# A change to a kernel

A Trainium2 kernel in raw Bass. Each change is traced through the code before it is run; then its result is given, and at the end why.

## The inputs

From the reference program:

~~~python
kernel_name = 'mk_perceiver_d2_seqx_r8_4eccc6'
~~~

The reference program's inputs, by name, type and shape:

~~~text
x: float32 [8, 32, 256]
ctx_2048: float32 [8, 512, 256]
mask_BxS2_bk0: bool [8, 512]
L0_attn_norm_w: float32 [256]
L0_attn_norm_b: float32 [256]
L0_attn_x_proj_w: float32 [256, 256]
L0_attn_dt_proj_w: float32 [256, 128]
L0_attn_dt_proj_b: float32 [256]
L0_attn_A_log: float32 [256, 64]
L0_attn_D_param: float32 [256]
L0_attn_out_proj_w: float32 [256, 256]
L0_ffn_gate_w: float32 [256, 64]
L0_ffn_bias: float32 [64]
L0_ffn_w_gate: float32 [64, 256, 96]
L0_ffn_w_up: float32 [64, 256, 96]
L0_ffn_w_down: float32 [64, 96, 256]
L0_ffn_ws_gate: float32 [256, 96]
L0_ffn_ws_up: float32 [256, 96]
L0_ffn_ws_down: float32 [96, 256]
L1_xattn_Wq: float32 [256, 256]
L1_xattn_bq: float32 [256]
L1_xattn_Wkv: float32 [256, 512]
L1_xattn_bkv: float32 [512]
L1_xattn_Wp: float32 [256, 256]
L1_xattn_bp: float32 [256]
L1_attn_W_in: float32 [1024, 256]
L1_attn_conv_w: float32 [512, 1, 4]
L1_attn_conv_b: float32 [512]
L1_attn_W_out: float32 [256, 512]
L1_attn_W_mlp1: float32 [1024, 256]
L1_attn_W_mlp2: float32 [256, 1024]
L1_ffn_gate_weight: float32 [16, 256]
L1_ffn_w_gate: float32 [16, 256, 176]
L1_ffn_w_up: float32 [16, 256, 176]
L1_ffn_w_down: float32 [16, 176, 256]
L1_ffn_ws_gate: float32 [256, 352]
L1_ffn_ws_up: float32 [256, 352]
L1_ffn_ws_down: float32 [352, 256]
~~~

## The kernel

This version passes the check below. Parts that the changes do not touch are left out, as marked.

~~~python
import concourse.bass as bass
from concourse import mybir
from contextlib import ExitStack
F32 = mybir.dt.float32
BF16 = mybir.dt.bfloat16
F16 = mybir.dt.float16
I32 = mybir.dt.int32
ALU = mybir.AluOpType
ACT = mybir.ActivationFunctionType
AX = mybir.AxisListType
ds = bass.ds
P = 128
B, L, D = 8, 32, 256
T = B * L
TC = T // P
KC = D // P
S = 512
NK = B * S
NKC = NK // P
LN_EPS = 1e-5
NEG = 1e30
ROUND = 12582912.0
N = 64
RANK = 128
# ... lines 25 to 35 left out
DC = 3
# ... lines 37 to 39 left out
RMAX = bass.bass_isa.ReduceOp.absmax
H, HD = 16, 16
INNER = 512
CONV = 4
MLP = 4 * D
class Steps:
    def __init__(self, eng, sem):
        self.eng, self.sem, self.n = eng, sem, 0
    def __call__(self, ins):
        self.n += 1
        ins.then_inc(self.sem, 1)
        self.eng.wait_ge(self.sem, self.n)
class LayerNorm:
    def __init__(self, nc, sb, sem, name):
        self.nc = nc
        self.stats = sb(name + "_stats", [P, TC, 6], F32)
        self.mv = sb(name + "_mean_var", [P, TC, 2], F32)
        self.ve = sb(name + "_var_eps", [P, TC], F32)
        self.std = sb(name + "_std", [P, TC], F32)
        self.rstd = sb(name + "_rstd", [P, TC], F32)
        self.var_ready = sem(name + "_var_ready")
        self.std_ready = sem(name + "_std_ready")
    def vector(self, dve, step, out, in_, done=None, each=None):
# ... lines 63 to 80 left out
        if each is not None:
            return
        if done is None:
            step(last)
        else:
            last.then_inc(done, 1)
    def scalar(self, act):
        act.wait_ge(self.var_ready, 1)
        self.nc.scalar.activation(self.std[:, :], self.ve[:, :], ACT.Sqrt).then_inc(self.std_ready, 1)
def transpose_tokens(nc, psum_bank, src, ident):
    out = psum_bank.rearrange("p (k t) -> p k t", k=KC)
    for t in range(TC):
        for k in range(KC):
            last = nc.tensor.transpose(out[:, k, t * P:(t + 1) * P], src[:, t, k * P:(k + 1) * P], ident[:, :])
    return last
def keep_warm(nc, g, bank, count, width=4):
    moving = g["onesb"][:, :].unsqueeze(1).to_broadcast([P, width, P])
    for _ in range(count):
        nc.tensor.matmul(bank[:, 0:width * P].rearrange("p (a b) -> p a b", a=width), g["identb"][:, :], moving,
                         start=True, stop=True)
def scope(nc):
    ctx = ExitStack()
    def sb(name, shape, dt=F32):
        return ctx.enter_context(nc.sbuf_tensor(name, shape, dt))
    def banks(name):
        return ctx.enter_context(nc.psum_tensor(name, [P, 8, 512], F32))
    def sem(name):
        return ctx.enter_context(nc.semaphore(name))
    return ctx, sb, banks, sem
def setup_stage(nc, d, g, sb, sem):
    g["x"] = sb("x_residual", [P, TC, D])
# ... lines 112 to 114 left out
    g["onesb"] = sb("ones_bf16", [P, P], BF16)
    g["before"] = sb("before_bf16", [P, P], BF16)
    g["zeros"] = sb("zeros", [P, P])
    g["w0_early"] = sb("w0_early", [P, 2, SLOT0])
# ... lines 119 to 123 left out
def xattn0_stage(nc, d, g):
    ctx, sb, banks, sem = scope(nc)
    x, ident, identb = g["x"], g["ident"], g["identb"]
    with ctx:
# ... lines 128 to 159 left out
        with nc.Block() as block:
            @block.sync
            def _(sp):
                sp.dma_start(x[:, :, :], d["x"].rearrange("(t p) c -> p t c", p=P)).then_inc(g["x_in"], 16)
                sp.dma_start(mask_i[:, :, :], d["mask"]).then_inc(mask_in, 16)
                for t in range(TC):
                    half = slice(t * NK // TC, (t + 1) * NK // TC)
                    sp.dma_start(ctxT[:, :, half], d["ctxT"][:, :, half]).then_inc(ctxT_in[t], 16)
                for t in range(TC):
                    half = slice(t * NKC // TC, (t + 1) * NKC // TC)
                    sp.dma_start(ctxk[:, half, :], d["ctx"][:, half, :]).then_inc(ctx_in[t], 16)
                sp.dma_start(g["shared0"][:, :], d["shared0"]).then_inc(g["shared_in"][0], 16)
                for s in range(2):
                    sp.dma_start(g["w0_early"][:, s, :], d["w0"][s]).then_inc(g["w0_in"][s], 16)
            @block.gpsimd
            def _(pool):
                for m in (ident, identb, g["zeros"]):
                    nc.gpsimd.memset(m[:, :], 0.0).then_inc(consts, 1)
                for m in (g["ones"], g["onesb"], g["before"]):
                    nc.gpsimd.memset(m[:, :], 1.0).then_inc(consts, 1)
                pool.wait_ge(consts, 6)
                for m in (ident, identb):
                    nc.gpsimd.affine_select(out=m[:, :], in_=m[:, :], compare_op=ALU.not_equal, fill=1.0, base=0,
                                            pattern=[[-1, P]], channel_multiplier=1).then_inc(consts, 1)
                nc.gpsimd.affine_select(out=g["before"][:, :], in_=g["before"][:, :], compare_op=ALU.is_gt, fill=0.0,
                                        base=0, pattern=[[1, P]], channel_multiplier=-1).then_inc(consts, 1)
                pool.wait_ge(consts, 9)
# ... lines 187 to 252 left out
def scan_stage(nc, d, g):
    ctx, sb, banks, sem = scope(nc)
    x, ident = g["x"], g["ident"]
    DCH = D // P
    NT = 4
    TILES = N // NT
    UN = 4
    EDGES = (0, 2 * NT, N // 2, 13 * NT, N)
    with ctx:
# ... lines 262 to 265 left out
        A = sb("b_A", [P, DCH, N])
# ... lines 267 to 325 left out
        def tiles_of(eng, body):
            for c in range(DCH):
                base = c * TILES
                with eng.Fori(0, TILES // UN - 1) as i:
                    for s in range(UN):
                        body(c, i * UN + s, i * UN + (base + s), s, True)
                for s in range(UN):
                    n = TILES - UN + s
                    body(c, n, base + n, s, s < UN - 2)
        def diagonal(eng, done, t, lo, hi):
            axes = [P, hi - lo, P]
            eng.tensor_tensor(bdiag[t][:, lo:hi, :], ident[:, :].unsqueeze(1).to_broadcast(axes),
                              bc[:, t, lo:hi].unsqueeze(2).to_broadcast(axes), ALU.mult).then_inc(done, 1)
        with nc.Block() as block:
            @block.sync
            def _(sp):
                for dst, name in ((xpT, "xprojT"), (dtwT, "dtwT"), (cols, "cols0"), (A, "A_log"), (outwT, "outwT")):
                    sp.dma_start(dst[:], d[name]).then_inc(w_in, 16)
                sp.wait_ge(cT_ready, 1)
                sp.dma_start(d["c_scratch"], cT[:, :]).then_inc(cT_stored, 16)
                sp.wait_ge(cT_stored, 16)
                src = d["c_scratch"].rearrange("(g n) t -> g (n t)", n=NT)
                for q in range(4):
                    part = slice(q * TILES // 4, (q + 1) * TILES // 4)
                    sp.dma_start(cb[:, part, :], src[part, :].partition_broadcast(P)).then_inc(cb_in, 16)
                    sp.wait_ge(cb_in, 16 * (q + 1))
            @block.gpsimd
            def _(pool):
# ... lines 354 to 362 left out
                def scale_by_c(c, n, m, s, more):
                    if c == 0 and s == 0:
                        pool.wait_ge(cb_in, n * (16 // UN) + 16)
                    pool.wait_ge(h_ready, m + (UN + 1))
                    hv = h[s][:, :].rearrange("p (t n q) -> p t n q", t=TC, n=NT)
                    cv = cb[:, ds(n, 1), :].rearrange("p o (n t q) -> p (o t) n q", t=TC, n=NT)
                    nc.gpsimd.tensor_tensor(hv, hv, cv, ALU.mult).then_inc(hc_ready, 1)
# ... lines 370 to 413 left out
                def scan(c, n, m, s, more):
                    dve.wait_ge(u_ready, m + 1)
                    dve.wait_ge(dA_ready, m * NT + NT)
                    dve.wait_ge(y_added, m + 1)
                    nc.vector.tensor_tensor_scan(h[s][:, :], dA[s % 2][:, :], ps[:, 2 * (s % 2):2 * (s % 2) + 2, :]
                                                 .rearrange("p a b -> p (a b)"), 0.0, ALU.mult, ALU.add).then_inc(h_ready, 1)
                def pair(c, n, m, s):
                    dve.wait_ge(hc_ready, m + 1)
                    hv = h[s][:, :].rearrange("p (t n q) -> p t n q", t=TC, n=NT)
                    nc.vector.tensor_tensor(hv[:, :, 0:NT // 2], hv[:, :, 0:NT // 2], hv[:, :, NT // 2:NT],
                                            ALU.add).then_inc(pair_ready, 1)
                def scan_ahead(c, n, m, s, more):
                    if more:
                        scan(c, n + 1, m + 1, (s + 1) % UN, True)
                    pair(c, n, m, s)
# ... lines 429 to 467 left out
                def decay(c, n, m, s, more):
                    act.wait_ge(h_ready, m + (UN - 1))
                    out = dA[s % 2][:, :].rearrange("p (t n b l) -> p t n b l", t=TC, n=NT, l=L)
                    src = dtT[:, c, :].rearrange("p (t b l) -> p t b l", t=TC, l=L)[:, :, :, 1:L]
                    for j in range(NT):
                        nc.scalar.activation(out[:, :, j, :, 1:L], src, ACT.Exp,
                                             scale=A[:, c, ds(n * NT + j, 1)]).then_inc(dA_ready, 1)
                tiles_of(act, decay)
            @block.tensor
            def _(pe):
# ... lines 478 to 511 left out
                def drive(c, n, m, s):
                    for t in range(TC):
                        last = nc.tensor.matmul(ps[:, 2 * (s % 2) + t, :], dtx[:, t, c * P:(c + 1) * P],
                                                bdiag[t][:, ds(n * NT, NT), :], start=True, stop=True)
                    last.then_inc(u_ready, 1)
                def sum_states(c, n, m, s, more):
                    if more:
                        pe.wait_ge(h_ready, m + (UN + 1))
                        nxt = c, n + 2
                        if isinstance(n, int) and n + 2 >= TILES:
                            nxt = c + 1, n + 2 - TILES
                        drive(*nxt, m + 2, s)
# ... lines 524 to 554 left out
class Moe:
    def __init__(self, name, groups, per, width, shared, unroll):
        self.name, self.groups, self.per, self.width = name, groups, per, width
        self.shared, self.unroll = shared, unroll
    def parts(self, w, width):
        n = KC * width
        return (w[:, 0:n].rearrange("p (k f) -> p k f", k=KC), w[:, n:2 * n].rearrange("p (k f) -> p k f", k=KC),
                w[:, 2 * n:].rearrange("p (c m) -> p c m", m=D))
MOE0 = Moe("c", NG0, EPG0, W0, F0, 4)
MOE1 = Moe("f", NG1, EPG1, W1, W1, 1)
def row_chunks(width):
    return [(c, min(P, width - c * P)) for c in range(-(-width // P))]
def route0(nc, dve, step, r, sem_logits, sem_sel, sem_count, g):
    dve.wait_ge(sem_logits, 1)
# ... lines 569 to 597 left out
def route1_logits(nc, dve, step, r, sem_max):
    dve.wait_ge(r.logits_ready, 1)
    step(nc.vector.tensor_reduce(r.nmax[:, :], r.logits_psum, AX.X, ALU.max, negate=True))
    step(nc.vector.tensor_tensor(r.scores[:, :, :], r.logits_psum,
                                 r.nmax[:, :].unsqueeze(2).to_broadcast([P, TC, E1]), ALU.add))
    nc.vector.tensor_copy(r.logit[:, :, :], r.scores[:, :, :]).then_inc(sem_max, 1)
def route1(nc, dve, step, r, sem_exp, g):
    dve.wait_ge(sem_exp, 1)
    step(nc.vector.tensor_reduce(r.sum[:, :], r.scores[:, :, :], AX.X, ALU.add))
    step(nc.vector.reciprocal(r.sum[:, :], r.sum[:, :]))
    step(nc.vector.tensor_tensor(r.ext[:, :, 0:E1], r.scores[:, :, :],
                                 r.sum[:, :].unsqueeze(2).to_broadcast([P, TC, E1]), ALU.mult))
    for t in range(TC):
        step(nc.vector.max(r.top[:, t, :], r.ext[:, t, :]))
        step(nc.vector.match_replace(r.rep[:, t, :], r.top[:, t, :], r.ext[:, t, :], -1.0))
    step(nc.vector.tensor_tensor(r.sel[:, :, :], r.rep[:, :, 0:E1], r.ext[:, :, 0:E1], ALU.not_equal))
    step(nc.vector.tensor_tensor(r.w[:, :, :], r.sel[:, :, :], r.ext[:, :, 0:E1], ALU.mult))
class Space:
    pass
def moe_stage(nc, d, g, moe):
# ... lines 618 to 622 left out
    W, UN = moe.width, moe.unroll
    rc = row_chunks(W)
    rc_shared = row_chunks(moe.shared)
    with ctx:
# ... lines 627 to 659 left out
        GU = [[ps[:, 2 * t + u, :] for u in range(2)] for t in range(TC)]
        AT = [ps[:, 4 + t, :] for t in range(TC)]
        ACC = [ps[:, 6 + t, 0:D] for t in range(TC)]
# ... lines 663 to 686 left out
        def half_steps(eng, body):
            rounds = moe.groups // UN
            with eng.Fori(0, rounds - 1) as i:
                for s in range(UN):
                    for t in range(TC):
                        body(i * UN + s, s, t, i * (2 * UN) + (2 + 2 * s + t), i, False)
            for s in range(UN):
                grp = (rounds - 1) * UN + s
                for t in range(TC):
                    body(grp, s, t, 2 + 2 * grp + t, rounds - 1, s == UN - 1)
        with nc.Block() as block:
            @block.sync
            def _(sp):
                sp.dma_start(gate_w[:, :, :], d[f"gate{nm}"]).then_inc(small_in, 16)
                if first:
                    sp.dma_start(r.bias[:, :], d["bias0"]).then_inc(small_in, 16)
                    for s in range(2, UN):
                        sp.dma_start(slots[s], d["w0"][s]).then_inc(g["w0_in"][s], 16)
                    with sp.Fori(0, moe.groups // UN - 1) as i:
                        for s in range(UN):
                            sp.wait_ge(down_done, i * (2 * UN) + (4 + 2 * s))
                            sp.dma_start(slots[s].unsqueeze(1), d["w0"][ds(i * UN + (UN + s), 1), :, :]
                                         .rearrange("o p f -> p o f")).then_inc(g["w0_in"][s], 16)
            @block.gpsimd
            def _(pool):
                nc.gpsimd.memset(r.ext[:, :, experts:], NEG).then_inc(pads_ready, 1)
                if first:
                    nc.gpsimd.memset(r.gext[:, :, G0:], NEG).then_inc(pads_ready, 1)
                    for spent in g["spent"]:
                        pool.sem_clear(spent)
# ... lines 717 to 733 left out
                def weigh(grp, s, t, q, i, end):
                    dve.wait_ge(silu_ready, q + 1)
                    nc.vector.tensor_tensor(prod[t][:, :], silu[t][:, :], GU[t][1][:, 0:W], ALU.mult).then_inc(prod_ready, 1)
                    dve.wait_ge(prod_ready, q - 1)
                    dve.wait_ge(aT_psum, q - 1)
                    wv = r.w[:, t, ds(grp * moe.per, moe.per)].unsqueeze(2).to_broadcast([P, moe.per, W // moe.per])
                    nc.vector.tensor_tensor(a[t][:, :].rearrange("p (e f) -> p e f", e=moe.per),
                                            prod[t][:, :].rearrange("p (e f) -> p e f", e=moe.per), wv,
                                            ALU.mult).then_inc(a_ready, 1)
# ... lines 743 to 747 left out
            def _(act):
# ... lines 749 to 763 left out
                def copy_aT(t, q, rows):
                    act.wait_ge(aT_psum, q + 1)
                    av = AT[t].rearrange("p (c m) -> p c m", m=P)
                    full = [c for c, k in rows if k == P]
                    if full:
                        last = nc.scalar.activation(aT[t][:, 0:len(full), :], av[:, 0:len(full), :], ACT.Copy)
                    if len(full) < len(rows):
                        c, k = rows[-1]
                        last = nc.scalar.activation(aT[t][0:k, c, :], av[0:k, c, :], ACT.Copy)
                    last.then_inc(aT_ready, 1)
                def silu_of(t, q):
                    act.wait_ge(gu_ready, q + 1)
                    nc.scalar.activation(silu[t][:, :], GU[t][0][:, 0:W], ACT.Silu).then_inc(silu_ready, 1)
# ... lines 777 to 779 left out
                def half(grp, s, t, q, i, end):
                    act.wait_ge(down_done, q - 1)
                    copy_aT(t, q, rc)
                    if not end:
                        silu_of(t, q + 2)
                half_steps(act, half)
            @block.tensor
            def _(pe):
# ... lines 788 to 797 left out
                def gate_up(t, parts, width):
                    for u in range(2):
                        for k in range(KC):
                            last = nc.tensor.matmul(GU[t][u][:, 0:width], xnT[:, k, t * P:(t + 1) * P], parts[u][:, k, :],
                                                    start=(k == 0), stop=(k == KC - 1))
                    last.then_inc(gu_ready, 1)
                def turn(t, q, rows):
                    pe.wait_ge(a_ready, q + 1)
                    for c, k in rows:
                        last = nc.tensor.transpose(AT[t][0:k, c * P:(c + 1) * P], a[t][:, c * P:c * P + k], ident[:, :])
                    last.then_inc(aT_psum, 1)
                def down(t, q, rows, parts, start, stop):
                    pe.wait_ge(aT_ready, q + 1)
                    for c, k in rows:
                        last = nc.tensor.matmul(ACC[t], aT[t][0:k, c, :], parts[2][0:k, c, :], start=(start and c == 0),
                                                stop=(stop and c == rows[-1][0]), skip_group_check=True)
                    last.then_inc(down_done, 1)
                def weights(grp, s):
                    if first:
                        return moe.parts(slots[s], W)
                    return [v.rearrange("p o k f -> p (o k) f") for v in (
                        g["w1"][:, ds(grp, 1), 0:KC * W].rearrange("p o (k f) -> p o k f", k=KC),
                        g["w1"][:, ds(grp, 1), KC * W:2 * KC * W].rearrange("p o (k f) -> p o k f", k=KC),
                        g["w1"][:, ds(grp, 1), 2 * KC * W:].rearrange("p o (k f) -> p o k f", k=DC))]
                def arrived(s, rnd):
                    if first:
                        pe.wait_ge(g["w0_in"][s], rnd * 16 + 16)
# ... lines 825 to 837 left out
                if first:
                    pe.wait_ge(sel_ready, 1)
                    for t in range(TC):
                        if t:
                            nc.tensor.matmul(r.count_psum[:, t, :], g["onesb"][:, :], r.selb[:, 0, :], start=True, stop=False)
                        last = nc.tensor.matmul(r.count_psum[:, t, :], g["before"][:, :], r.selb[:, t, :],
                                                start=(t == 0), stop=True)
                    last.then_inc(count_ready, 1)
                def half(grp, s, t, q, i, end):
                    turn(t, q, rc)
                    if not end:
                        if t == 0:
                            arrived((s + 1) % UN, i + (1 if s == UN - 1 else 0))
                        gate_up(t, weights(grp + 1, (s + 1) % UN), W)
                    down(t, q, rc, weights(grp, s), False, end)
                half_steps(pe, half)
K_PARTS = 3
KPS = 2
def layer1_memory(nc, d, g, sb, sem):
    g["v"] = sb("v", [P, NKC, D])
    g["vam"] = sb("v_absmax", [P, D])
    g["qs"] = sb("qs", [P, TC, H, 100], BF16)
    g["kT_stored"] = [sem(f"kT_stored{s}") for s in range(2)]
    g["w_inT"] = sb("w_inT", [P, KC, 2 * INNER])
    g["w_inT_in"] = sem("w_inT_in")
def layer1_experts(nc, d, g, sb, sem):
    g["w1"] = sb("w1", [P, NG1, SLOT1])
    g["shared1"] = sb("shared1", [P, SLOT1])
    g["w1_in"] = sem("w1_in")
PRODUCTS = ((0, 0), (0, 1), (0, 2), (1, 0), (1, 1), (2, 0))
QROWS = len(PRODUCTS) * HD
def quantize_queries(nc, step, src, scaled, out, rest, s, rs, absmax, qs, done):
# ... lines 870 to 877 left out
    def columns(part):
        by_row = qs[:, :, :, 0:QROWS].rearrange("p t h (e j) -> p (t h) e j", j=len(PRODUCTS))
        return [by_row[:, :, :, j] for j, (pq, _) in enumerate(PRODUCTS) if pq == part]
    def part_to(src_, part):
        for c in columns(part):
            step(nc.vector.tensor_copy(c, src_))
        return columns(part)[0]
    p0 = part_to(q3, 0)
    step(nc.vector.tensor_tensor(r3, q3, p0, ALU.subtract))
# ... lines 887 to 889 left out
def kv_stage(nc, d, g):
    ctx, sb, banks, sem = scope(nc)
    x, ident, identb = g["x"], g["ident"], g["identb"]
    STEPS = NKC // KPS
    KEYS = KPS * P
    with ctx:
# ... lines 896 to 943 left out
        CH = 5
        def all_steps(eng, body):
            for s in range(2):
                body(s, s, 0, True)
            with eng.Fori(1, STEPS // 2 - 1) as i:
                for s in range(2):
                    body(i * 2 + s, s, i, True)
            for s in range(2):
                body(STEPS - 2 + s, s, STEPS // 2 - 1, False)
        def psum_kv(s, part):
            return ps[:, 2 * s + part, :].rearrange("p (c n) -> p c n", n=D)
        psT = [ps[:, 4 + 2 * s:6 + 2 * s, :].rearrange("p a b -> p (a b)").bitcast(BF16)[:, 0:K_PARTS * KC * KEYS]
               .rearrange("p (q n) -> p q n", n=KEYS) for s in range(2)]
        with nc.Block() as block:
# ... lines 958 to 964 left out
                def load(m, s, i, more):
                    if more:
                        ahead = m * KEYS + 2 * KEYS
                        if not isinstance(m, int):
                            ahead = sp.snap(ahead)
                        sp.wait_ge(kv_psum, m + 1)
                        sp.dma_start(cT[s][:, :, :], d["ctxT"][:, :, ds(ahead, KEYS)]).then_inc(cT_in[s], 16)
                all_steps(sp, load)
            @block.vector
            def _(dve):
# ... lines 975 to 985 left out
                def copy_turned(m, s, i):
                    dve.wait_ge(kT_psum, m + 3)
                    dve.wait_ge(kT_ready, m + 2)
                    dve.wait_ge(kT_stored[s], i * 16 + 16)
                    nc.vector.tensor_copy(kT[s][:, :, :], psT[s]).then_inc(kT_ready, 1)
                def quantize_keys(m, s, i, more):
# ... lines 992 to 1005 left out
                    nc.vector.tensor_tensor(kq[s][:, :, :].rearrange("p c (h e) -> p (c h) e", e=HD), i3,
                                            sc[:, :].unsqueeze(2).to_broadcast([P, KPS * H, HD]), ALU.mult).then_inc(kq_ready, 1)
                    if isinstance(m, int) and m == STEPS - 1:
                        dve.wait_ge(part2_ready, m)
                        dve.wait_ge(part0_ready, m + 1)
# ... lines 1011 to 1028 left out
            def _(pool):
# ... lines 1030 to 1036 left out
                def split(m, s, i, more):
                    if isinstance(m, int) and m == STEPS - 1:
                        return
                    pool.wait_ge(part0_ready, m + 1)
                    nc.gpsimd.tensor_tensor(rest[s][:, :, :], kq[s][:, :, :], parts[s][:, 0], ALU.subtract).then_inc(rest_ready, 1)
                    pool.wait_ge(part1_ready, m + 1)
                    nc.gpsimd.tensor_tensor(parts[s][:, 2], rest[s][:, :, :], parts[s][:, 1], ALU.subtract).then_inc(part2_ready, 1)
                all_steps(pool, split)
            @block.scalar
            def _(act):
# ... lines 1047 to 1064 left out
                def copy_values(m, s):
                    act.wait_ge(kv_psum, m + 1)
                    nc.scalar.activation(v[:, ds(m * KPS, KPS), :], psum_kv(s, 1), ACT.Copy).then_inc(v_read, 1)
                def copy_turned(m, s, i):
                    act.wait_ge(kT_psum, m + 3)
                    act.wait_ge(kT_stored[s], i * 16 + 16)
                    nc.scalar.activation(kT[s][:, :, :], psT[s], ACT.Copy).then_inc(kT_ready, 1)
                def store(m, s):
                    act.wait_ge(kT_ready, m + 3)
                    act.dma_start(g["kT_store"][:, :, ds(m * KEYS, KEYS)], kT[s][:, :, :]).then_inc(kT_stored[s], 16)
                def split(m, s, i, more):
# ... lines 1076 to 1078 left out
                    if more or s == 0:
                        copy_values(m + 1, 1 - s)
                    before = not (isinstance(m, int) and m == 0)
                    final = isinstance(m, int) and m == STEPS - 1
                    if before and not final:
                        copy_turned(m - 1, 1 - s, i - 1 + s)
                    act.wait_ge(rest_ready, m + 3)
                    nc.scalar.activation(parts[s][:, 1], rest[s][:, :, :], ACT.Copy).then_inc(part1_ready, 1)
                    if before:
                        store(m - 1, 1 - s)
                for s in range(2):
                    act.sem_inc(kT_stored[s], 16)
                copy_values(0, 0)
                all_steps(act, split)
                store(STEPS - 1, 1)
                act.wait_ge(v_read, STEPS + 2)
            @block.tensor
            def _(pe):
                pe.sem_inc(kT_psum, 2)
                keep_warm(nc, g, ps[:, 7, :], 10)
                pe.wait_ge(xn_ready, 1)
                transpose_tokens(nc, ps[:, 4, :], xn, ident).then_inc(xnT_psum, 1)
                pe.wait_ge(xnT_ready, 1)
                pe.wait_ge(w_in, 48)
                for t in range(TC):
                    for k in range(KC):
                        last = nc.tensor.matmul(ps[:, 5, t * D:(t + 1) * D], xnT[:, k, t * P:(t + 1) * P], wq[:, k, :],
                                                start=(k == 0), stop=(k == KC - 1))
                last.then_inc(q_psum, 1)
                def project(m, s, i):
                    pe.wait_ge(cT_in[s], i * 16 + 16)
                    pe.wait_ge(k_read, m + 1)
                    pe.wait_ge(v_read, m + 1)
                    for part in range(2):
                        cols = slice(part * D, (part + 1) * D)
                        for j in range(KPS):
                            for k in range(KC):
                                nc.tensor.matmul(psum_kv(s, part)[:, j, :], cT[s][:, k, j * P:(j + 1) * P], wkv[:, k, cols],
                                                 start=(k == 0), stop=False)
                            last = nc.tensor.matmul(psum_kv(s, part)[:, j, :], g["onesb"][0:K_PARTS * 32, :],
                                                    bias_rows[:, cols], start=False, stop=True)
                    last.then_inc(kv_psum, 1)
                def turn(m, s, i, more):
                    if more:
                        project(m + 2, s, i + 1)
                    else:
                        pe.wait_ge(k_read, STEPS + 1)
                        keep_warm(nc, g, ps[:, 0, :], 12 if s == 0 else 6)
                    pe.wait_ge(part2_ready, m + 1)
                    pe.wait_ge(kT_ready, m + 1)
                    for q in range(K_PARTS):
                        for k in range(KC):
                            for j in range(KPS):
                                last = nc.tensor.transpose(psT[s][:, q * KC + k, j * P:(j + 1) * P],
                                                           parts[s][:, q, j, k * P:(k + 1) * P], identb[:, :])
                    last.then_inc(kT_psum, 1)
                pe.wait_ge(bias_ready, 3 * K_PARTS)
                for s in range(2):
                    project(s, s, 0)
                all_steps(pe, turn)
LOG255 = 5.541263545158426
HALF_ULP_ONE = 1024.0
def xattn1_stage(nc, d, g):
    ctx, sb, banks, sem = scope(nc)
    x, ident, identb = g["x"], g["ident"], g["identb"]
    QT = 4
    QUARTER = NK // QT
    CPQ = QUARTER // P
    APH = TC * QT
    HPB = 4
    LOADED = 16 * len(PRODUCTS)
    BY_DMA = (0,)
    BY_PE = tuple(j for j in range(APH) if j // QT not in BY_DMA)
    EVEN = tuple(j for j in BY_PE if j % 2 == 0)
    ODD = tuple(j for j in BY_PE if j % 2 == 1)
    RING = tuple(j for j in BY_PE if j < 2) + ("values",) + tuple(j for j in BY_PE if j >= 2)
    TURN_BANK = 6
    with ctx:
        wp = sb("d_wp", [P, KC, D])
        bp = sb("d_bp", [P, D])
        spent = g["w0_early"][:, :, :].rearrange("p s f -> p (s f)")
        qs = g["qs"]
        qT = sb("d_qT", [P, H, T], BF16)
        kst = [sb(f"d_kst{s}", [QROWS, NK], BF16) for s in range(2)]
        ident16 = sb("d_ident_f16", [P, P], F16)
        nm = sb("d_nmax", [P, TC, H, QT])
        zp = sb("d_zpart", [P, TC, H, QT])
        mb = sb("d_mm_log255", [P, TC, H, QT])
        log255 = sb("d_log255", [P, QT])
        rz = sb("d_rz", [P, TC, H])
        dm = sb("d_dm", [P, TC, H, QT])
        lift = [sb(f"d_lift{t}", [P, QT]) for t in range(TC)]
        e = [sb(f"d_e{j}", [P, QUARTER])[:, :] for j in range(4)] \
            + [spent[:, j * QUARTER:(j + 1) * QUARTER] for j in range(4)]
        r = [sb(f"d_rounded{t}", [P, NK], F16) for t in range(TC)]
        pT = [sb(f"d_probsT{s}", [P, TC, NKC, P], F16) for s in range(2)]
        unlift = sb("d_minus_1024", [P, P], F16)
        vall = sb("d_v_absmax", [P, D])
        sv = sb("d_v_scale", [P, D])
        rsv = sb("d_v_rscale", [P, D])
        vhf = [sb(f"d_vh_scaled{s}", [P, NKC, HD]) for s in range(2)]
        vh = [sb(f"d_vh{s}", [P, NKC, HD], F16) for s in range(2)]
        o = sb("d_o", [P, TC, D])
        oT = sb("d_oT", [P, KC, T])
        ps = banks("d_psum")
        flat = ps[:, :, :].rearrange("p a b -> p (a b)")
        flatb = flat.bitcast(BF16)
        chain = sem("d_dve_chain")
        w_in = sem("d_w_in")
        k_in = [sem(f"d_k_in{s}") for s in range(2)]
        ident_ready = sem("d_ident_ready")
        qT_psum = sem("d_qT_psum")
        qTa_ready = sem("d_qTa_ready")
        qTv_ready = sem("d_qTv_ready")
        scores_ready = sem("d_scores_ready")
        nm_ready = sem("d_nm_ready")
        mb_ready = sem("d_mb_ready")
        e_ready = sem("d_e_ready")
        lift_ready = sem("d_lift_ready")
        r_ready = sem("d_r_ready")
        turn_psum = sem("d_turn_psum")
        turned_in = [sem(f"d_turned_in{t}") for t in range(TC)]
        even_copied = sem("d_even_copied")
        odd_copied = sem("d_odd_copied")
        av_done = sem("d_av_done")
        vall_ready = sem("d_vall_ready")
        rsv_ready = sem("d_rsv_ready")
        vhf_ready = sem("d_vhf_ready")
        vh_ready = sem("d_vh_ready")
        o_ready = sem("d_o_ready")
        dm_ready = sem("d_dm_ready")
        de_ready = sem("d_de_ready")
        o_scaled = sem("d_o_scaled")
        oT_psum = sem("d_oT_psum")
        oT_ready = sem("d_oT_ready")
        out_psum = sem("d_out_psum")
        def rounds(body):
            for m in range(H + 2):
                body(m)
        def quarter(m, j):
            slot = (m * APH + j) % 3
            return flat[:, slot * QUARTER:(slot + 1) * QUARTER]
        def turn_bank(m, use):
            return TURN_BANK + (m * len(RING) + RING.index(use)) % 2
        def turn_tile(m, j):
            return ps[:, turn_bank(m, j), :].bitcast(F16)
        def head_cols(h):
            return slice(h * HD, (h + 1) * HD)
        def tile_of(a, j):
            t, f = j // QT, j % QT
            return a[t][:, f * QUARTER:(f + 1) * QUARTER]
        with nc.Block() as block:
            @block.sync
            def _(sp):
# ... lines 1233 to 1235 left out
                def load_keys(row, s):
                    for j, (_, pk) in enumerate(PRODUCTS):
                        sp.dma_start(kst[s][j:QROWS:len(PRODUCTS), :], parts[pk, row:row + HD, :]).then_inc(k_in[s], 16)
                for s in range(2):
                    load_keys(s * HD, s)
# ... lines 1241 to 1243 left out
                def turn_unit(m, t):
                    sp.wait_ge(r_ready, m * APH + (t + 1) * QT)
                    if m >= 2:
                        sp.wait_ge(av_done, m + 1)
                    sp.dma_start_transpose(pT[m % 2][:, t, :, :], r[t][:, :]).then_inc(turned_in[t], 16)
                for m in range(H):
                    if 0 in BY_DMA:
                        turn_unit(m, 0)
                    if m + 2 < H:
                        sp.wait_ge(scores_ready, m * APH + APH)
                        load_keys((m + 2) * HD, m % 2)
                    if 1 in BY_DMA:
                        turn_unit(m, 1)
            @block.gpsimd
            def _(pool):
# ... lines 1259 to 1261 left out
                def scale_values(m, s):
                    cols = slice(m * HD, (m + 1) * HD)
                    if m >= 2:
                        pool.wait_ge(vh_ready, m - 1)
                    nc.gpsimd.tensor_tensor(vhf[s][:, :, :], g["v"][:, :, cols],
                                            rsv[:, cols].unsqueeze(1).to_broadcast([P, NKC, HD]), ALU.mult).then_inc(vhf_ready, 1)
                def round_head(m, s):
                    scale_values(m, s)
                    for j in range(APH):
                        t, f = j // QT, j % QT
                        pool.wait_ge(lift_ready, m * TC + (t + 1))
                        pool.wait_ge(e_ready, m * APH + (j + 1))
                        if m >= 1 and j in BY_PE:
                            pool.wait_ge(turn_psum, (m - 1) * len(BY_PE) + BY_PE.index(j) + 1)
                        elif m >= 1 and f == 0:
                            pool.wait_ge(turned_in[t], m * 16)
                        nc.gpsimd.tensor_scalar(tile_of(r, j), e[j], lift[t][:, f:f + 1], HALF_ULP_ONE, ALU.mult,
                                                ALU.add).then_inc(r_ready, 1)
# ... lines 1280 to 1282 left out
            def _(dve):
# ... lines 1284 to 1292 left out
                def value_scale():
                    dve.wait_ge(vall_ready, 1)
                    step(nc.vector.tensor_scalar(sv[:, :], vall[:, :], 1.0 / 127.0, 1e-8, ALU.mult, ALU.max))
                    nc.vector.reciprocal(rsv[:, :], sv[:, :]).then_inc(rsv_ready, 1)
                def search(m, j):
                    t, f = j // QT, j % QT
                    dve.wait_ge(scores_ready, m * APH + (j + 1))
                    nc.vector.tensor_reduce(nm[:, t, m:m + 1, f:f + 1], quarter(m, j).unsqueeze(1), AX.X, ALU.max,
                                            negate=True).then_inc(nm_ready, 1)
                    if f == QT - 1:
                        dve.wait_ge(nm_ready, m * APH + (j + 1))
                        nc.vector.tensor_tensor_scan(mb[:, t, m, :], nm[:, t, m, :], log255[:, :], NEG, ALU.min,
                                                     ALU.add).then_inc(mb_ready, 1)
                def copy_even(m, j):
                    t, f = j // QT, j % QT
                    dve.wait_ge(turn_psum, m * len(BY_PE) + (BY_PE.index(j) + 1 - len(BY_PE)))
                    if 3 <= m < H + 2:
                        dve.wait_ge(av_done, m)
                    nc.vector.tensor_scalar(pT[1 - m % 2][:, t, f * CPQ:(f + 1) * CPQ, :].rearrange("p c q -> p (c q)"),
                                            turn_tile(m, j), -HALF_ULP_ONE, None, ALU.add).then_inc(even_copied, 1)
                def finish(m):
                    dve.wait_ge(av_done, m + 1)
                    nc.vector.tensor_copy(o[:, :, head_cols(m - 2)], ps[:, turn_bank(m, "values"), 0:TC * HD]
                                          .rearrange("p (t e) -> p t e", t=TC)).then_inc(o_ready, 1)
                def round_values(m):
                    s = m % 2
                    dve.wait_ge(vhf_ready, m + 1)
                    if 2 <= m < H:
                        dve.wait_ge(av_done, m + 1)
                    nc.vector.tensor_scalar(vh[s][:, :, :], vhf[s][:, :, :], ROUND, ROUND, ALU.add, ALU.subtract)\
                      .then_inc(vh_ready, 1)
                def vector_head(m):
                    for j in range(APH):
                        if m < H:
                            search(m, j)
                        if m == 0 and j == 2:
                            value_scale()
                        if j in EVEN and 1 <= m < H + 1:
                            copy_even(m, j)
                        if j == 2 and 2 <= m < H + 2:
                            finish(m)
                        if j == 5 and m < H:
                            round_values(m)
                rounds(vector_head)
# ... lines 1337 to 1342 left out
                step(nc.vector.reciprocal(rz[:, :, :], rz[:, :, :]))
                dve.wait_ge(o_ready, H)
                o4 = o[:, :, :].rearrange("p t (h e) -> p t h e", e=HD)
                step(nc.vector.tensor_tensor(o4, o4, rz[:, :, :].unsqueeze(3).to_broadcast([P, TC, H, HD]), ALU.mult))
                nc.vector.tensor_tensor(o[:, :, :], o[:, :, :], sv[:, :].unsqueeze(1).to_broadcast([P, TC, D]),
                                        ALU.mult).then_inc(o_scaled, 1)
                dve.wait_ge(w_in, 32)
                step(nc.vector.tensor_tensor(x[:, :, :], x[:, :, :], bp[:, :].unsqueeze(1).to_broadcast([P, TC, D]), ALU.add))
                dve.wait_ge(out_psum, 1)
                step(nc.vector.tensor_tensor(x[:, :, :], x[:, :, :], ps[:, 1, :].rearrange("p (t c) -> p t c", t=TC), ALU.add))
            @block.scalar
            def _(act):
                act.preload_act_table(ACT.Exp)
                for b in (0, 2):
                    act.wait_ge(qT_psum, b + 1)
                    nc.scalar.activation(qT[0:QROWS, b * HPB:(b + 1) * HPB, :],
                                         flatb[0:QROWS, b * HPB * T:(b + 1) * HPB * T]
                                         .rearrange("p (h t) -> p h t", h=HPB), ACT.Copy).then_inc(qTa_ready, 1)
                def exps(m, j):
                    t, f = j // QT, j % QT
                    act.wait_ge(nm_ready, m * APH + (j + 1))
                    if 1 <= m < H:
                        act.wait_ge(r_ready, m * APH + (j + 1 - APH))
                    nc.scalar.activation(e[j].unsqueeze(1), quarter(m, j).unsqueeze(1), ACT.Exp, bias=nm[:, t, m:m + 1, f],
                                         accum_out=zp[:, t, m:m + 1, f]).then_inc(e_ready, 1)
                    if f == QT - 1:
                        act.wait_ge(mb_ready, m * TC + (t + 1))
                        nc.scalar.activation(lift[t][:, :].unsqueeze(1), nm[:, t, m:m + 1, :], ACT.Exp, scale=-1.0,
                                             bias=mb[:, t, m:m + 1, QT - 1]).then_inc(lift_ready, 1)
                def copy_odd(m, j):
                    t, f = j // QT, j % QT
                    act.wait_ge(turn_psum, m * len(BY_PE) + (BY_PE.index(j) + 1 - len(BY_PE)))
                    if 3 <= m < H + 2:
                        act.wait_ge(av_done, m)
                    nc.scalar.activation(pT[1 - m % 2][:, t, f * CPQ:(f + 1) * CPQ, :].rearrange("p c q -> p (c q)"),
                                         turn_tile(m, j), ACT.Copy, bias=-HALF_ULP_ONE).then_inc(odd_copied, 1)
                def scalar_head(m):
                    for j in range(APH):
                        if j in ODD and 1 <= m < H + 1:
                            copy_odd(m, j)
                        if m < H:
                            exps(m, j)
                rounds(scalar_head)
                act.wait_ge(dm_ready, 1)
                nc.scalar.activation(dm[:, :, :, :], dm[:, :, :, :], ACT.Exp).then_inc(de_ready, 1)
                act.wait_ge(oT_psum, 1)
                nc.scalar.activation(oT[:, :, :], ps[:, 0, :].rearrange("p (k t) -> p k t", k=KC),
                                     ACT.Copy).then_inc(oT_ready, 1)
            @block.tensor
            def _(pe):
                for hd in range(H):
                    for t in range(TC):
                        q = hd * TC + t
                        last = nc.tensor.transpose(flatb[0:QROWS, q * P:(q + 1) * P], qs[:, t, hd, 0:QROWS], identb[:, :])
                    if hd % HPB == HPB - 1:
                        last.then_inc(qT_psum, 1)
                pe.sem_inc(av_done, 2)
                pe.wait_ge(qTa_ready, 2)
                pe.wait_ge(qTv_ready, 2)
                pe.wait_ge(ident_ready, 2)
                def scores(m, j):
                    t, f = j // QT, j % QT
                    if j == 0:
                        pe.wait_ge(k_in[m % 2], (m // 2 + 1) * LOADED)
                    if 1 <= m < H or j >= 3:
                        pe.wait_ge(e_ready, m * APH + (j - 2))
                    for b in range(QUARTER // 512):
                        at = f * QUARTER + b * 512
                        last = nc.tensor.matmul(quarter(m, j)[:, b * 512:(b + 1) * 512], qT[0:QROWS, m:m + 1, t * P:(t + 1) * P],
                                                kst[m % 2][0:QROWS, at:at + 512], start=True, stop=True)
                    last.then_inc(scores_ready, 1)
                def bank_free(m, use):
                    at, back = RING.index(use) - 2, 0
                    while at < 0:
                        at, back = at + len(RING), back + 1
                    before = RING[at]
                    if before == "values":
                        if 2 + back <= m:
                            pe.wait_ge(o_ready, m - (1 + back))
                    elif 1 + back <= m <= H + back:
                        copied, some = ((even_copied, EVEN), (odd_copied, ODD))[before % 2]
                        pe.wait_ge(copied, m * len(some) + (some.index(before) + 1 - (1 + back) * len(some)))
                def turn(m, j):
                    pe.wait_ge(r_ready, m * APH + (j + 1 - APH))
                    bank_free(m, j)
                    for b in range(CPQ):
                        last = nc.tensor.transpose(turn_tile(m, j)[:, b * P:(b + 1) * P], tile_of(r, j)[:, b * P:(b + 1) * P],
                                                   ident16[:, :])
                    last.then_inc(turn_psum, 1)
                def values(m, t):
                    out = ps[:, turn_bank(m, "values"), t * HD:(t + 1) * HD]
                    if t == 0:
                        bank_free(m, "values")
                        pe.wait_ge(vh_ready, m - 1)
                    if t in BY_DMA:
                        pe.wait_ge(turned_in[t], m * 16 - 16)
                    else:
                        pe.wait_ge(even_copied, m * len(EVEN) - len(EVEN))
                        pe.wait_ge(odd_copied, m * len(ODD) - len(ODD))
                    for b in range(NKC):
                        last = nc.tensor.matmul(out, pT[m % 2][:, t, b, :], vh[m % 2][:, b, :], start=(b == 0),
                                                stop=(b == NKC - 1 and t not in BY_DMA))
                        if t in BY_DMA:
                            last = nc.tensor.matmul(out, unlift[:, :], vh[m % 2][:, b, :], start=False, stop=(b == NKC - 1))
                    if t == TC - 1:
                        last.then_inc(av_done, 1)
                def tensor_head(m):
                    for j in range(APH):
                        if m < H:
                            scores(m, j)
                        if j == 2 and 2 <= m < H + 2:
                            values(m, 1)
                        if j in BY_PE and 1 <= m < H + 1:
                            turn(m, j)
                        if j == 1 and 2 <= m < H + 2:
                            values(m, 0)
                rounds(tensor_head)
                keep_warm(nc, g, ps[:, 2, :], 3)
                pe.wait_ge(o_scaled, 1)
                transpose_tokens(nc, ps[:, 0, :], o, ident).then_inc(oT_psum, 1)
                keep_warm(nc, g, ps[:, 2, :], 2)
                pe.wait_ge(oT_ready, 1)
                for t in range(TC):
                    for k in range(KC):
                        last = nc.tensor.matmul(ps[:, 1, t * D:(t + 1) * D], oT[:, k, t * P:(t + 1) * P], wp[:, k, :],
                                                start=(k == 0), stop=(k == KC - 1))
                last.then_inc(out_psum, 1)
def rms_norm(nc, dve, step, out, in_, ss, root_ready, count, done):
    dve.wait_ge(root_ready, count)
    step(nc.vector.tensor_scalar(ss[:, :, 1], ss[:, :, 1], 1e-12, None, ALU.max))
    step(nc.vector.reciprocal(ss[:, :, 1], ss[:, :, 1]))
    step(nc.vector.tensor_scalar(ss[:, :, 1], ss[:, :, 1], D ** 0.5, None, ALU.mult))
    nc.vector.tensor_tensor(out[:, :, :], in_[:, :, :], ss[:, :, 1:2].to_broadcast([P, TC, D]), ALU.mult).then_inc(done, 1)
def conv_stage(nc, d, g):
    ctx, sb, banks, sem = scope(nc)
    x, ident = g["x"], g["ident"]
    EC = INNER // P
    MC = MLP // P
    with ctx:
        w_in = g["w_inT"]
        w_out = sb("e_w_outT", [P, EC, D])
        mlp1 = sb("e_mlp1T", [P, KC, MLP])
        mlp2 = sb("e_mlp2T", [P, MC, D])
        conv = sb("e_conv", [P, EC, CONV + 1])
        y = sb("e_y", [P, TC, D])
        y1 = sb("e_y1", [P, TC, D])
        hn = sb("e_hn", [P, TC, D])
        sq = sb("e_sq", [P, TC, D])
        ss = sb("e_ss", [P, TC, 2])
        hT = sb("e_hT", [P, KC, T])
        h2T = sb("e_h2T", [P, KC, T])
        xc = sb("e_xc", [P, EC, T])
# ... lines 1495 to 1517 left out
        def xz(c):
            return ps[:, c // 2, (c % 2) * T:(c % 2 + 1) * T]
        with nc.Block() as block:
            @block.sync
            def _(sp):
                for dst, name in ((conv, "conv"), (w_out, "w_outT"), (mlp1, "mlp1T"), (mlp2, "mlp2T")):
                    sp.dma_start(dst[:], d[name]).then_inc(weights_in, 16)
                sp.dma_start(g["shared1"][:, :], d["shared1"]).then_inc(g["shared_in"][1], 16)
                for grp in range(NG1):
                    sp.dma_start(g["w1"][:, grp, :], d["w1"][grp]).then_inc(g["w1_in"], 16)
# ... lines 1528 to 1533 left out
                def gate(c):
                    dve.wait_ge(sx_ready, c + 1)
                    dve.wait_ge(sz_ready, EC // 2)
                    nc.vector.tensor_tensor(gy[:, c, :], sx[:, c, :], sz[:, c, :], ALU.mult).then_inc(gy_ready, 1)
# ... lines 1538 to 1566 left out
                def root(in_, count):
                    for t in range(TC):
                        act.wait_ge(y_ready, (count - 1) * TC + t + 1)
                        nc.scalar.activation(sq[:, t, :], in_[:, t, :], ACT.Square, accum_out=ss[:, t, 0:1]).then_inc(ss_ready, 1)
                    act.wait_ge(ss_ready, count * TC)
                    nc.scalar.activation(ss[:, :, 1], ss[:, :, 0], ACT.Sqrt).then_inc(root_ready, 1)
                def copy_hT(dst, count):
                    act.wait_ge(hT_psum, count)
                    nc.scalar.activation(dst[:, :, :], ps[:, 6 + count - 1, :].rearrange("p (k t) -> p k t", k=KC),
                                         ACT.Copy).then_inc(hT_ready, 1)
# ... lines 1577 to 1629 left out
def store_stage(nc, d, g):
    ctx, sb, banks, sem = scope(nc)
    with ctx:
        out_done = sem("out_done")
        with nc.Block() as block:
            @block.sync
            def _(sp):
                sp.dma_start(d["out"].rearrange("(t p) c -> p t c", p=P), g["x"][:, :, :]).then_inc(out_done, 16)
                sp.wait_ge(out_done, 16)
# ... lines 1639 to 1653 left out
def kernel(**inputs):
# ... lines 1655 to 1657 left out
    def rows(a):
        return np.ascontiguousarray(np.broadcast_to(a.reshape(1, -1), (P, a.size)))
    def chunks(a):
        return np.ascontiguousarray(a.reshape(-1, P, a.shape[-1]).transpose(1, 0, 2))
    i = {k: np.asarray(v) for k, v in inputs.items()}
    ctxt = i["ctx_2048"].reshape(NK, D)
# ... lines 1664 to 1671 left out
    def by_channel(*rows_):
        return np.ascontiguousarray(np.stack([r.reshape(KC, P) for r in rows_]).transpose(2, 0, 1))
    arrays |= {
        "xprojT": chunks(np.ascontiguousarray(i["L0_attn_x_proj_w"].T)),
# ... lines 1676 to 1680 left out
    def groups(name, experts, per, f):
        n = experts // per
        gate, up = (i[name + w].reshape(n, per, KC, P, f).transpose(0, 3, 2, 1, 4).reshape(n, P, KC * per * f)
                    for w in ("gate", "up"))
        down = i[name + "down"].reshape(n, per * f, D)
        rows_ = -(-per * f // P) * P
        down = np.concatenate([down, np.zeros((n, rows_ - per * f, D), down.dtype)], axis=1)
        down = down.reshape(n, rows_ // P, P, D).transpose(0, 2, 1, 3).reshape(n, P, -1)
        return np.ascontiguousarray(np.concatenate([gate, up, down], axis=2))
    def shared(name):
        f = i[name + "gate"].shape[1]
        one = {name + w: i[name + w][None] for w in ("gate", "up", "down")}
        i.update(one)
        return groups(name, 1, 1, f)[0]
    arrays |= {
        "w_inT": chunks(np.ascontiguousarray(i["L1_attn_W_in"].T)),
# ... lines 1697 to 1716 left out
    d = {n: nc.dram_tensor(f"in_{n}", a.shape, mybir.dt.from_np(a.dtype), kind="ExternalInput").ap()
         for n, a in arrays.items()}
    d["out"] = nc.dram_tensor("out", (T, D), F32, kind="ExternalOutput").ap()
    d["c_scratch"] = nc.dram_tensor("c_scratch", (N, T), F32).ap()
    d["kT_scratch"] = nc.dram_tensor("kT_scratch", (3, D, NK), BF16).ap()
    build(nc, d)
    r = run_bass_kernel_spmd(nc, [{f"in_{n}": a for n, a in arrays.items()}], core_ids=[0])
    return r.results[0]["out"].reshape(B, L, D)
~~~

## The check

Each version is built for the chip and then run in the instruction-level simulator with its race detector on. The run must end, and the outputs must be finite and agree with the reference within bounds. A version can fail by a data race, a semaphore race, a deadlock, NaN or inf, wrong values, a read of memory that it has not written, or a refusal by the build. The simulator fills memory that was never written with NaN and refuses most reads of bytes that still belong to an earlier tile.

## Change 1, to the kernel above

~~~diff
--- before.py
+++ after.py
@@ -1147,7 +1147,7 @@
     APH = TC * QT
     HPB = 4
     LOADED = 16 * len(PRODUCTS)
-    BY_DMA = (0,)
+    BY_DMA = ()
     BY_PE = tuple(j for j in range(APH) if j // QT not in BY_DMA)
     EVEN = tuple(j for j in BY_PE if j % 2 == 0)
     ODD = tuple(j for j in BY_PE if j % 2 == 1)
~~~

### Trace

1. One hunk: `BY_DMA = (0,)` becomes `BY_DMA = ()`. Derived constants: BY_PE goes from (4..7) to (0..7), EVEN to (0,2,4,6), ODD to (1,3,5,7), RING from ("values",4,5,6,7) to (0,1,"values",2,3,4,5,6,7), length 9. Touched: r, pT, PSUM banks 6 and 7, and semaphores r_ready, turn_psum, even_copied, odd_copied, o_ready, turned_in and av_done.

2. DMA path. `turn_unit` is no longer called, so turned_in never rises. Its printed waiters are in `values` under `t in BY_DMA` and in `round_head` under `elif`, reached only if j is not in BY_PE. Both are now dead. `unlift` also goes unread.

3. Reuse of r. Pool writes head m, tile j after `turn_psum >= (m-1)*8 + j + 1`. Turn(m,j), which reads head m-1, is exactly that increment: at m=1, j=0 it is 1; at m=15, j=7 it is 120. Turn waits `r_ready >= 8m + j - 7`, giving 1 at (1,0) and 128 at (16,7). Both counts match.

4. pT. Copies in round m write `pT[1 - m % 2]` after `av_done >= m`; av_done starts at 2 and reaches m after values of round m-1, the last reader of that slot. Values of round m wait even_copied and odd_copied at 4m-4, all copies through round m-1; at m=17 both are 64, the full totals. Closed.

5. Legality. A turn tile is 8 blocks x 128 F16 = 1024 x 2 B = 2048 B, one bank. DVE and ACT now do for t=0 the same shaped copies as for t=1. Even tiles use pT columns f*8 to f*8+8, disjoint from the odd ones. No allocation changes size.

6. Could the longer ring deadlock? PE order per round is turn 0, turn 1, values t=0, values t=1, turn 2 to 7, matching RING. Turn(m,3) wants o_ready m-1 from finish(m), which DVE runs after copy_even(m,2); that needs turn(m,2), already issued. Turn(m,2) wants copy_odd(m,1), which ACT reaches after exps(m,0). Scores(m,j) wants exps(m,j-3). No cycle appears.

7. Bank protection in a middle round, m=5. Use 0 looks back to tile 6 of round 4: even_copied 16. Use 1 looks to tile 7: odd_copied 16. "values" looks to tile 0: even_copied 17. Use 2 looks to tile 1: odd_copied 17. Use 3 looks to "values": o_ready 4. The chain holds, each use guarding the one two back.

8. Round 1, where `values` does not run since it needs m >= 2. Banks are 6 + (9 + index) % 2: tile 0 (index 0) in bank 7, tile 1 in 6, values (index 2) in 7 but skipped, tile 2 (index 3) in 6, tile 3 (index 4) in 7. Who guards tile 0's bank before tile 3 overwrites it? `bank_free(1, 3)` finds before == "values", and `if 2 + back <= m` is 2 <= 1, false: no wait. The wait on tile 0's copy sits only in `bank_free(m, "values")`, which is not called in round 1.

9. Does another wait order them? The reader is DVE `copy_even(1, 0)`, incrementing even_copied to 1. PE before turn(1,3): scores(1,3) waits e_ready 9, meaning exps(1,0), needing nm_ready 9 from search(1,0). DVE issues search(1,0) before copy_even(1,0), so this does not cover the copy. Turn(1,3) waits r_ready 4, from head 0. Turn(1,2) waits odd_copied 1, from ACT copy_odd(1,1), which follows exps(1,0) and needs turn_psum 2. None depends on copy_even(1,0). Search(1,1), the first DVE step after it, is needed only by exps(1,1) and so scores(1,4), after turn(1,3).

10. So the transposes of turn(1,3) overwrite bank 7 with nothing ordering them behind the DVE read of tile 0. The Trainium skill's PSUM page says engines sharing a bank and quadrant must be semaphore-guarded, and hardware does not arbitrate. In the old ring "values" came first, so no earlier tile in round 1 lay behind the skipped slot.

11. Round 17: values use bank 7, last held by tile 6 of round 16; its copy is covered by even_copied 64. This end is sound.

12. Forecast: the missing order exists on every schedule, though an actual overlap depends on timing. A race detector should report turn(1,3) against copy_even(1,0) in bank 7. Wrong values from lost tile 0 data rank behind. The counts elsewhere hold.

Verdict before the run: it fails with a data race (chance of passing: 8 in 100).

### Result

The version failed with a data race.

~~~text
PsumBankConflict: PSUM bank conflict (core 0): PE WRITE(d_psum) and the earlier DVE READ(d_psum) both use PSUM bank 7, partitions 0-31, and nothing orders them: the earlier instruction is DVE instruction #439 and engine PE is only synchronized with DVE instructions through #438.
Prior Instruction I-3620 : DVE TensorScalarPtr wait:S[d_turn_psum]>=1 out=[dt.float16@d_probsT0_set:[[8192, 128], [1, 1024]]] in=[dt.float16@d_psum_set+7168:[[8192, 128], [1, 1024]], -1024] op0=AluOpType.add reverse0=False op1=AluOpType.bypass reverse1=False apply_transpose=False is_tensor_scalar_addr=False is_scalar_tensor_tensor=False is_tensor_tensor_scan=False negate_second_output=False  update:S[d_even_copied]++1
Current Instruction I-4933 :  PE Matmult wait:S[d_r_ready]>=4 out=[dt.float16@d_psum_set+7168:[[8192, 128], [1, 128]]] in=[dt.float16@d_ident_f16_set:[[128, 128], [1, 128]], dt.float16@d_rounded0_set+3072:[[4096, 128], [1, 128]]] start_tensor_calc=True stop_tensor_calc=True is_transpose=True tile_size=(128, 128) tile_position=(0, 0) 
~~~

## Trying a fix

Steps 8 to 10 found it: I-3620, DVE #439, with `d_turn_psum`>=1 is copy_even(1, 0); I-4933, with `d_r_ready`>=4 and rounded0 offset 3072, is turn(1, 3), both in bank 7. `bank_free` must look past the absent "values" to tile 0 and wait for even_copied 1.

~~~diff
--- before.py
+++ after.py
@@ -1414,4 +1414,6 @@
                 def bank_free(m, use):
                     at, back = RING.index(use) - 2, 0
+                    if m == 1 and at >= 0 and RING[at] == "values":
+                        at -= 2
                     while at < 0:
                         at, back = at + len(RING), back + 1
~~~

Only use 3 of round 1 changes: `at` goes from 2 to 0, so PE waits for even_copied 4 + (1 - 4) = 1 before turn(1, 3). DVE reaches that copy after search(1, 0), whose scores PE issued earlier, and needs only turn_psum 1, so no cycle arises. Later rounds keep their guards, and round 17 is covered by even_copied 64. What remains is a second fault in the t=0 path or in left-out lines, which seems unlikely. Chance of passing: 90 in 100.

The patched version passed the check.

The run confirms the cure: PE now waits for tile 0's copy before tile 3 reuses bank 7, and the rest of the t=0 path passes too; the patched version was not run on a chip. The wait adds only the order the bank needs. The whole change stays. The printed `bank_free` shows no other place to mend.

## Why change 1 failed

The message reports that nothing orders the two engines on bank 7. By the Trainium skill's PSUM page, two engines on one bank and quadrant must be ordered by a semaphore, because the hardware does not arbitrate. The passing kernel's ring began with "values", so the skipped slot had no tile before it in round 1. On a chip the two accesses could collide if they overlap, and the copy would read tile 3's data in place of tile 0's where the write came first.

The trace in hindsight. The forecast was right. Steps 8 and 9 decided it: the skipped "values" slot, then e_ready 9 reaching only `search(1, 0)`.

Two absolute words are too wide, without effect on the finding. Step 8, "sits only in `bank_free(m, "values")`": `bank_free(1, 4)` waits `even_copied` 2, which also covers tile 0's copy, but after `turn(1, 3)`. Step 9, "needed only by exps(1,1)": the scan into `mb` and the `lift` activation also read that column of `nm`, later.

The failing run settles the bank and the pair. Step 6's freedom from deadlock is supported by the patched version, which ran to the end with one wait more.

To carry over. When a change lengthens or reorders a ring of PSUM bank uses, check the first and last rounds for slots that are skipped: a wait that looks exactly one use of the bank back must then reach the last use that really ran, unless another wait already orders that use, as `even_copied` 64 does in round 17.
